# A change to a kernel

A Trainium2 kernel in raw Bass. Each change is traced through the code before it is run; then its result is given, and at the end why.

## The inputs

From the reference program:

~~~python
kernel_name = 'mk_gnn_preln_d1_gnn_r8_429d09'
_drawn_inputs = setup_inputs
def setup_inputs(seed: int=0):
    np.random.seed(seed)
    _w = jnp.asarray
    def _rec_inputs():
        import jax
        import jax.numpy as jnp
        _gk = jax.random.key(seed)
        x = -8.776e-05 + 1 * jax.random.normal(jax.random.fold_in(_gk, 1), (6250, 256), jnp.float32)
        _s = jax.random.randint(jax.random.fold_in(_gk, 2), (100000,), 0, 6250, jnp.int32)
        _d = jax.random.randint(jax.random.fold_in(_gk, 3), (100000,), 0, 6250, jnp.int32)
        _loop = jnp.arange(6250, dtype=jnp.int32)
        src = jnp.concatenate([_s, _d, _loop])
        dst = jnp.concatenate([_d, _s, _loop])
        _o = jnp.argsort(dst, stable=True)
        src = src[_o]
        dst = dst[_o]
        edge_type_8 = jax.random.randint(jax.random.fold_in(_gk, 12), (206250,), 0, 8, jnp.int32)
        return (x, src, dst, edge_type_8)
    x, src, dst, edge_type_8 = _rec_inputs()
    def _L0_gnn_setup():
        import jax, jax.numpy as jnp
        import numpy as np
        N_NODES = 2500
        N_EDGES = 80000
        D = 256
        N_RELS = 8
        N_BASES = 4
        LN_EPS = 1e-05
        key = jax.random.key(seed)
        ks = jax.random.split(key, 8)
        node_feats = jax.random.normal(ks[0], (N_NODES, D), dtype=jnp.float32)
        src = jax.random.randint(ks[1], (N_EDGES,), 0, N_NODES, dtype=jnp.int32)
        dst = jax.random.randint(ks[2], (N_EDGES,), 0, N_NODES, dtype=jnp.int32)
        edge_types = jax.random.randint(ks[3], (N_EDGES,), 0, N_RELS, dtype=jnp.int32)
        basis = jax.random.normal(ks[4], (N_BASES, D, D), dtype=jnp.float32) * (1.0 / np.sqrt(D))
        comp = jax.random.normal(ks[5], (N_RELS, N_BASES), dtype=jnp.float32) * (1.0 / np.sqrt(N_BASES))
        loop_w = jax.random.normal(ks[6], (D, D), dtype=jnp.float32) * (1.0 / np.sqrt(D))
        h_bias = jnp.zeros((D,), dtype=jnp.float32)
        ln_gamma = jnp.ones((D,), dtype=jnp.float32)
        ln_beta = jnp.zeros((D,), dtype=jnp.float32)
        return {'node_feats': node_feats, 'src': src, 'dst': dst, 'edge_types': edge_types, 'basis': basis, 'comp': comp, 'loop_w': loop_w, 'h_bias': h_bias, 'ln_gamma': ln_gamma, 'ln_beta': ln_beta}
    _L0_gnn_all = _L0_gnn_setup()
    _L0_gnn_in = {k: v for k, v in _L0_gnn_all.items() if k in ('basis', 'comp', 'loop_w', 'h_bias', 'ln_gamma', 'ln_beta')}
    del _L0_gnn_all
    return {'x': x, 'src': src, 'dst': dst, 'edge_type_8': edge_type_8, 'L0_gnn_basis': _L0_gnn_in['basis'], 'L0_gnn_comp': _L0_gnn_in['comp'], 'L0_gnn_loop_w': _L0_gnn_in['loop_w'], 'L0_gnn_h_bias': _L0_gnn_in['h_bias'], 'L0_gnn_ln_gamma': _L0_gnn_in['ln_gamma'], 'L0_gnn_ln_beta': _L0_gnn_in['ln_beta']}
def setup_inputs(seed=0):
    import zlib
    import numpy as np
    out = dict(_drawn_inputs(seed))
    spreads = {'L0_gnn_h_bias': (0.0, 0.567), 'L0_gnn_ln_gamma': (1.0, 0.2), 'L0_gnn_ln_beta': (0.0, 0.1)}
    factors = {}
    for name, (base, spread) in spreads.items():
        noise = np.random.default_rng([zlib.crc32(name.encode()), seed]).standard_normal(out[name].shape)
        drawn = base * np.exp(spread * noise) if base else spread * noise
        out[name] = jnp.asarray(drawn.astype(out[name].dtype))
    for name, factor in factors.items():
        out[name] = (out[name] * factor).astype(out[name].dtype)
    return out
~~~

## The kernel

This version passes the check below. Parts that the changes do not touch are left out, as marked.

~~~python
from contextlib import ExitStack
import numpy as np
import concourse.bass as bass
from concourse import mybir
F32 = mybir.dt.float32
I32 = mybir.dt.int32
U8 = mybir.dt.uint8
ALU = mybir.AluOpType
ACT = mybir.ActivationFunctionType
AX = mybir.AxisListType.X
P = 128
EPS = 1e-5
def build_rgcn(nc, x, src, dst, etype, basis, comp, loop_w, h_bias, ln_gamma, ln_beta, out):
    N, D = x.shape
    E = src.shape[0]
    NB = basis.shape[0]
    NR = comp.shape[0]
    HALVES = D // P
    KB = HALVES * NB
    GT = 6
    SG = 11
    WIN = 32
    STEP = 2 * P
    ST = SG * GT
    NG = -(-E // (GT * P))
    NT = NG * GT
    S_LAST = N // STEP
    LAST_G = NG - S_LAST * SG
    LAST_T = -(-E // P) - (NG - 1) * GT
    assert 0 < LAST_G <= SG and ST <= P
    AW = 2 * STEP + 2 * WIN
    SETTLED = 4
    SETTLED_LAST = 1
    APART = 3
    assert SETTLED_LAST == 1 and LAST_G > 3
    SP_TILE = (SG - 1, GT - 1)
    ROW_B = 4 * D
    LOADS = 32
    assert LAST_G < SG
    EB = -(-NT // P)
    FULL_T, REST_E = E // P, E % P
    MAIN_T = (FULL_T // P) * P
    REST_T = FULL_T - MAIN_T
    ROWS = N // P
    REST_N = N - ROWS * P
    CR = 6
    NCHUNK = ROWS // CR
    XS = 6
    assert ROWS % CR == 0 and NCHUNK > XS
    NPAIR = N // STEP
    assert N - NPAIR * STEP == REST_N
    AGG_ROWS = -(-(N + P) // P) * P
    DB = NB * D
    h_table = nc.dram_tensor("h_table", [N, D], F32, kind="Internal").ap()
    row_table = nc.dram_tensor("row_table", [S_LAST, P], I32, kind="Internal").ap()
    agg_table = nc.dram_tensor("agg_table", [AGG_ROWS, DB], F32, kind="Internal").ap()
    ctx = ExitStack()
    with ctx:
        def sb(name, shape, dt=F32):
            return ctx.enter_context(nc.sbuf_tensor(name, shape, dt))
        def ps(name, shape):
            return ctx.enter_context(nc.psum_tensor(name, shape, F32))
        def sem(name):
            return ctx.enter_context(nc.semaphore(name))
# ... lines 65 to 101 left out
        eps_sb = sb("eps_sb", [P, 1])
        rstd = [sb(f"rstd{i}", [P, CR]) for i in range(XS)]
        nmr = [sb(f"nmr{i}", [P, CR]) for i in range(XS)]
        bn_g = sb("bn_g", [P, GT, 6])
        mv_g = [sb(f"mv_g{i}", [P, GT, 2]) for i in range(2)]
        RS = 3
        rstd_g = [sb(f"rstd_g{i}", [P, GT]) for i in range(RS)]
        nmr_g = [sb(f"nmr_g{i}", [P, GT]) for i in range(RS)]
        src_now = sb("src_now", [P, ST], I32)
        row_at = sb("row_at", [S_LAST, P], I32)
        row_now = sb("row_now", [1, P], I32)
        gath = sb("gath", [P, SG, GT, D])
        gath_b = gath[:, :, :, :].bitcast(U8)
        h_bytes = h_table.rearrange("n d -> (n d)").bitcast(U8)
        typ_is = sb("typ_is", [P, ST, NR])
        typ_comp = typ_comp_mem[:, :].rearrange("p (t b r) -> p t b r", b=NB, r=NR)
        here = sb("here", [P, GT, WIN])
        MS = 3
        M = sb("M", [P, MS, GT, NB, WIN])
        SLOTS = range(3)
        REST = 2
        PAIR = ((0, P), (1, P))
        LAST_TILES = PAIR + ((REST, REST_N),)
# ... lines 125 to 153 left out
        at = 512
# ... lines 155 to 177 left out
        s_h = sem("s_h")
        s_hd = [sem(f"s_hd{i}") for i in range(XS)]
        s_hr = sem("s_hr")
        s_first = sem("s_first")
        s_chk = sem("s_chk")
        s_cnt = sem("s_cnt")
        s_flag = sem("s_flag")
        held = sem("held")
        s_stage = sem("s_stage")
        s_gath = [sem(f"s_gath{j}") for j in range(SG)]
        s_rsrc = sem("s_rsrc")
        s_rscale = sem("s_rscale")
        s_rtab = sem("s_rtab")
        s_rnow = sem("s_rnow")
        s_row = sem("s_row")
        s_bn_g = sem("s_bn_g")
        s_std_g = sem("s_std_g")
        s_ps = sem("s_ps")
        s_rows = sem("s_rows")
        s_coef = sem("s_coef")
        s_here = sem("s_here")
        s_M = sem("s_M")
        s_agg = sem("s_agg")
        s_flush = sem("s_flush")
        s_shift = sem("s_shift")
# ... lines 203 to 223 left out
        g_aT = sem("g_aT")
        g_aTc = sem("g_aTc")
        block = ctx.enter_context(nc.Block())
        def hold(eng, semaphore, value):
            eng.wait_ge(semaphore, value)
            eng.sem_inc(held, 1)
        def tiles_in(groups, j):
            return LAST_T if groups < SG and j == groups - 1 else GT
        def pool_tiles(groups, j):
            return tiles_in(groups, j) - (groups == SG and j == SP_TILE[0])
        def gathered(groups, s, j):
            if groups == SG or j == SP_TILE[0]:
                return s * (16 * pool_tiles(SG, j)) + 16 * GT
            return s * (16 * pool_tiles(SG, j)) + 16 * (GT - pool_tiles(SG, j) + tiles_in(groups, j))
        def last_of(q):
            return 0 if q == REST else S_LAST - 1
        def first_rows_in(eng):
            for j in range(SG):
                eng.wait_ge(s_gath[j], 16 * GT)
        def bn_steps(i):
            return 0 if i == 0 else 4 * i - 2
        pads = (0, N - 1, NR)
        x_rows = x[0:ROWS * P, :].rearrange("(p r) d -> p r d", p=P)
        h_rows = h_table[0:ROWS * P, :].rearrange("(p r) d -> p r d", p=P)
        SRC, DST, TYP = range(3)
        PARTS = ((SRC, 0, 1), (DST, 0, EB), (SRC, 1, EB), (TYP, 0, EB))
        G_BATCH = 4
# ... lines 251 to 254 left out
        def tr_bank(i):
            return (p_wide[:, 0:512], p_wide[:, 512:1024], p_sum[0][:, :], p_sum[1][:, :])[i % 4]
        def sp_load_nt(sp, q, row, rows):
            sp.dma_start(x_nt[q][0:rows, :], x[bass.ds(row, rows), :]).then_inc(s_ld[q], 16)
            sp.dma_start(h_nt[q][0:rows, :], h_table[bass.ds(row, rows), :]).then_inc(s_ld[q], 16)
        def sp_store_nt(sp, q, k, row, rows):
            sp.wait_ge(s_res[q], k + 1)
            sp.dma_start(out[bass.ds(row, rows), :], y_nt[q][0:rows, :]).then_inc(s_out[q], 16)
        def sp_node_tiles(sp, k, row, tiles, sums=None):
            for i, (q, rows) in enumerate(tiles):
                if sums is not None:
                    sums(q, row + i * P, rows)
                sp_load_nt(sp, q, row + i * P, rows)
            for i, (q, rows) in enumerate(tiles):
                sp_store_nt(sp, q, k, row + i * P, rows)
            for q, rows in tiles:
                hold(sp, s_out[q], k * 16 + 16)
        @block.sync
        def _(sp):
            def load_list(n, a, b0):
                sp.dma_start(raw[n][:, b0:MAIN_T // P, :],
                             a[b0 * P * P:MAIN_T * P].rearrange("(b t e) -> t b e", t=P, e=P)).then_inc(s_raw[n], 16)
                sp.wait_ge(s_pad, n + 1)
                if REST_T:
                    sp.dma_start(raw[n][0:REST_T, EB - 1, :],
                                 a[MAIN_T * P:FULL_T * P].rearrange("(t e) -> t e", e=P)).then_inc(s_raw[n], 16)
                if REST_E:
                    sp.dma_start(raw[n][REST_T:REST_T + 1, EB - 1, 0:REST_E],
                                 a[FULL_T * P:E].rearrange("(t e) -> t e", t=1)).then_inc(s_raw[n], 16)
            def load_x(c):
                if c >= XS:
                    sp.wait_ge(s_hd[c % XS], 16 * (c // XS))
                sp.dma_start(xc[c % XS][:, :, :], x_rows[:, c * CR:(c + 1) * CR, :]).then_inc(s_x[c % XS], 16)
            sp.dma_start(raw[SRC][:, 0, :], src[0:P * P].rearrange("(t e) -> t e", e=P)).then_inc(s_src0, 16)
            sp.dma_start(xr[:, :], x[ROWS * P:N, :]).then_inc(s_xr, 16)
            load_x(0)
            load_list(DST, dst, 0)
            load_x(1)
            load_x(2)
            load_list(SRC, src, 1)
            load_list(TYP, etype, 0)
            sp.dma_start(comp_sb[:, :, :].rearrange("p r b -> p (r b)"),
                         comp.rearrange("r b -> (r b)").partition_broadcast(P)).then_inc(s_comp, 16)
            sp.dma_start(row_at[:, :], src[0:S_LAST * ST * P].rearrange("(s t e) -> s t e", t=ST, e=P)[
                :, SP_TILE[0] * GT + SP_TILE[1], :]).then_inc(s_rsrc, 16)
            for c in range(3, NCHUNK):
                load_x(c)
            for to, what in ((basis_sb[:, :, :, :], basis.rearrange("b (h p) o -> p b h o", p=P)),
                             (loop_sb[:, :, :], loop_w.rearrange("(h p) o -> p h o", p=P)),
                             (bias_sb[:, :], h_bias.partition_broadcast(P)),
                             (gamma_sb[:, :], ln_gamma.partition_broadcast(P)),
                             (beta_sb[:, :], ln_beta.partition_broadcast(P))):
                sp.dma_start(to, what).then_inc(s_par, 16)
            sp.wait_ge(s_rscale, 1)
            sp.dma_start(row_table[:, :], row_at[:, :]).then_inc(s_rtab, 16)
            sp.wait_ge(s_flag, 1)
            windows = sp.value_load(flag_i[0:1, 0:1], min_val=0, max_val=1)
            for i in range(XS):
                sp.wait_ge(s_hd[i], 16 * len(range(i, NCHUNK, XS)))
            sp.wait_ge(s_hr, 16)
            def list_rows(s):
                sp.dma_start(row_now[0:1, :], row_table[bass.ds(s, 1), :]).then_inc(s_rnow, 16)
            def fetch_rows(s):
                hold(sp, s_rnow, s * 16)
                hold(sp, s_agg, s * SG)
                j, t = SP_TILE
                for p0 in range(0, P, LOADS):
                    _, at = nc.values_load_multi_w_load_instructions(
                        row_now[0:1, p0:p0 + LOADS], engines=[mybir.EngineType.SP], min_val=0,
                        max_val=(N - 1) * ROW_B,
                        skip_runtime_bounds_check_because="the copy that uses it checks its own bounds")
                    for i in range(LOADS):
                        p = p0 + i
                        sp.dma_start(gath_b[p:p + 1, j, t, :],
                                     h_bytes[bass.ds(at[i], ROW_B)].rearrange("(a e) -> a e", a=1)
                                     ).then_inc(s_row, 16)
            with sp.If(windows):
                sp_load_nt(sp, REST, NPAIR * STEP, REST_N)
                sp.wait_ge(s_rtab, 16)
                with sp.Fori(1, S_LAST) as s:
                    list_rows(s)
                    for q, rows in PAIR:
                        sp_load_nt(sp, q, s * STEP - STEP + q * P, rows)
                    fetch_rows(s)
                    for q, rows in PAIR:
                        sp_store_nt(sp, q, s - 1, s * STEP - STEP + q * P, rows)
                    for q, rows in PAIR:
                        hold(sp, s_out[q], s * 16)
                sp_node_tiles(sp, S_LAST - 1, (S_LAST - 1) * STEP, PAIR)
                sp_store_nt(sp, REST, 0, NPAIR * STEP, REST_N)
            with sp.Else():
                sp.wait_ge(g_zeroed, 1)
                sp.dma_start(agg_table.rearrange("(j p) c -> p j c", p=P),
                             g_zero.unsqueeze(1).to_broadcast([P, AGG_ROWS // P, DB])).then_inc(g_clear, 16)
                sp.wait_ge(g_added, 16 * NT)
                def load_sums(q, row, rows):
                    sp.dma_start(agg_nt[q][0:rows, :], agg_table[bass.ds(row, rows), :]).then_inc(g_ld[q], 16)
                with sp.Fori(0, NPAIR) as i:
                    sp_node_tiles(sp, i, i * STEP, PAIR, load_sums)
# ... lines 354 to 358 left out
        def _(pool):
            pool.memset(ident[:, :], 0.0).then_inc(s_const, 1)
            pool.memset(ones[:, :], 1.0).then_inc(s_const, 1)
            pool.wait_ge(s_const, 2)
            pool.affine_select(out=ident[:, :], in_=ident[:, :], compare_op=ALU.not_equal, fill=1.0,
                               base=0, pattern=[[-1, P]], channel_multiplier=1).then_inc(s_const, 1)
            pool.memset(eps_sb[:, :], EPS).then_inc(s_eps, 1)
            for n in (DST, SRC, TYP):
                pool.memset(raw[n][:, EB - 1, :], pads[n]).then_inc(s_pad, 1)
            pool.affine_select(out=below[:, :], in_=ones[:, :], compare_op=ALU.is_gt, fill=0.0,
                               base=0, pattern=[[-1, P]], channel_multiplier=1)
            pool.iota(iota_i[:, 0:WIN], pattern=[[1, WIN]], base=0, channel_multiplier=0)
            pool.iota(waste_i[:, :], pattern=[[0, 1]], base=N, channel_multiplier=1).then_inc(s_const, 1)
            pool.wait_ge(s_const, 4)
            pool.tensor_copy(iota_win[:, :], iota_i[:, 0:WIN])
            pool.tensor_copy(iota_rel[:, :], iota_i[:, 0:NR])
            pool.tensor_copy(waste[:, :], waste_i[:, :]).then_inc(s_const, 1)
            pool.wait_ge(s_const, 5)
            pool.iota(iota_i[:, :], pattern=[[-STEP, S_LAST + 1], [0, SG]], base=STEP, channel_multiplier=0)
            pool.memset(least[:, :, 0:SETTLED_LAST], 0.0)
            pool.memset(least[:, 0:S_LAST, SETTLED_LAST:SETTLED], 0.0)
            pool.memset(least[:, S_LAST, SETTLED_LAST:SG], float(STEP))
            pool.memset(least[:, 0:S_LAST, SETTLED:SG], float(STEP)).then_inc(s_const, 1)
            def gather(table, to, index, semaphore):
                pool.indirect_dma_start(to, None, table,
                                        bass.IndirectOffsetOnAxis(ap=index, axis=0)).then_inc(semaphore, 16)
            pool.wait_ge(s_stage, 2)
            for j in range(SG):
                for t in range(GT):
                    gather(x, gath[:, j, t, :], src_now[:, j * GT + t:j * GT + t + 1], s_gath[j])
            pool.wait_ge(s_flag, 1)
            windows = pool.value_load(flag_i[0:1, 0:1], min_val=0, max_val=1)
            for i in range(XS):
                pool.wait_ge(s_hd[i], 16 * len(range(i, NCHUNK, XS)))
            pool.wait_ge(s_hr, 16)
            def superstep(s, groups):
                for j in range(groups):
                    hold(pool, s_agg, (s - 1) * SG + j + 1)
                    if j == 0 or j == GT:
                        hold(pool, s_stage, s * 2 + (1 if j == 0 else 2))
                    for t in range(pool_tiles(groups, j)):
                        gather(h_table, gath[:, j, t, :], src_now[:, j * GT + t:j * GT + t + 1], s_gath[j])
            with pool.If(windows):
                with pool.Fori(1, S_LAST) as s:
                    superstep(s, SG)
                superstep(S_LAST, LAST_G)
            with pool.Else():
                first_rows_in(pool)
                pool.wait_ge(g_clear, 16)
                with pool.Fori(0, NT) as k:
                    hold(pool, g_staged, k + 1)
                    gather(h_table, g_rows, g_src, g_gath)
                    hold(pool, g_copied, k + 1)
                    pool.indirect_dma_start(
                        agg_table, bass.IndirectOffsetOnAxis(ap=g_dst_i, axis=0), g_sums, None,
                        compute_op=ALU.add).then_inc(g_added, 16)
        def pe_transpose_h(pe, q, k, rows):
            hold(pe, s_ld[q], (k + 1) * 32)
            for half in range(HALVES):
                last = nc.tensor.transpose(p_out[q][:, D + half * P:D + half * P + rows],
                                           h_nt[q][0:rows, half * P:(half + 1) * P], ident[0:rows, 0:rows])
            last.then_inc(s_hT[q], 1)
        def pe_node_tile_h(pe, q, k, rows):
            hold(pe, s_hTc[q], k + 1)
            nc.tensor.matmul(p_out[q][0:rows, 0:D], ones[0:1, 0:rows], bias_sb[0:1, :], start=True, stop=False)
            for half in range(HALVES):
                nc.tensor.matmul(p_out[q][0:rows, 0:D], hT_nt[q][:, half, 0:rows], loop_sb[:, half, :],
                                 start=False, stop=False)
        def pe_node_tile_sums(pe, q, rows, sums):
            for half in range(HALVES):
                for b in range(NB):
                    last = nc.tensor.matmul(p_out[q][0:rows, 0:D], sums(half, b), basis_sb[:, b, half, :],
                                            start=False, stop=(half == HALVES - 1 and b == NB - 1))
            last.then_inc(s_mm[q], 1)
        @block.tensor
        def _(pe):
# ... lines 435 to 454 left out
            pe.wait_ge(s_par, 16 * 5)
            def acc_tile(at, rows):
                return lambda half, b: acc[:, half * NB + b, at:at + rows]
            def group(s, j, groups):
                g = s * SG + j
                tiles = tiles_in(groups, j)
                if isinstance(s, int) and s == 0:
                    pe.wait_ge(s_rows, j + 1)
                else:
                    hold(pe, s_gath[j], gathered(groups, s, j))
                    if groups == SG and j == SP_TILE[0]:
                        hold(pe, s_row, s * (16 * P))
                free = g - 1 if j < 2 else g - 2
                if not (isinstance(s, int) and s == 0 and j < MS):
                    hold(pe, s_flush, free)
                pe.wait_ge(s_M, g + 1)
                for half in range(HALVES):
                    for t in range(tiles):
                        last = nc.tensor.matmul(p_sum[j % MS][:, half * P:(half + 1) * P],
                                                gath[:, j, t, half * P:(half + 1) * P],
                                                M[:, j % MS, t, :, :].rearrange("p b w -> p (b w)"),
                                                start=(t == 0), stop=(t == tiles - 1))
                last.then_inc(s_agg, 1)
            def superstep(s, groups):
                first = isinstance(s, int) and s == 0
                for j in range(groups):
                    group(s, j, groups)
                    if groups < SG and j == 0:
                        for q, rows in LAST_TILES:
                            pe_transpose_h(pe, q, last_of(q), rows)
                    for q in range(0 if first or groups < SG else 2):
                        if j == SETTLED + q * APART - 1:
                            pe_transpose_h(pe, q, s - 1, P)
                        if j == SETTLED + q * APART:
                            pe_node_tile_h(pe, q, s - 1, P)
                            hold(pe, s_flush, s * SG + SETTLED)
                            pe_node_tile_sums(pe, q, P, acc_tile(q * P, P))
                    if groups < SG and j < len(LAST_TILES):
                        q, rows = LAST_TILES[j]
                        pe_node_tile_h(pe, q, last_of(q), rows)
                        if q != REST:
                            hold(pe, s_flush, s * SG + SETTLED_LAST)
                            pe_node_tile_sums(pe, q, rows, acc_tile(q * P, rows))
# ... lines 498 to 514 left out
                def node_tile(q, k, n, rows):
                    pe_transpose_h(pe, q, k, rows)
                    hold(pe, g_ld[q], k * 16 + 16)
                    for c in range(KB):
                        last = nc.tensor.transpose(p_wide[:, c * P:c * P + rows],
                                                   agg_nt[q][0:rows, c * P:(c + 1) * P], ident[0:rows, 0:rows])
                    last.then_inc(g_aT, 1)
                    hold(pe, g_aTc, n + 1)
                    pe_node_tile_h(pe, q, k, rows)
                    pe_node_tile_sums(pe, q, rows, lambda half, b: aggT_nt[q][
                        :, (b * HALVES + half) * P:(b * HALVES + half) * P + rows])
# ... lines 526 to 530 left out
        def act_copy_h(act, q, k, rows):
            act.wait_ge(s_hT[q], k + 1)
            nc.scalar.copy(hT_nt[q][:, :, 0:rows],
                           p_out[q][:, D:2 * D].rearrange("p (h r) -> p h r", h=HALVES)[:, :, 0:rows]
                           ).then_inc(s_hTc[q], 1)
        def act_gelu(act, q, k, rows):
            act.wait_ge(s_z[q], k * 2 + 1)
            nc.scalar.activation(z_nt[q][0:rows, :], z_nt[q][0:rows, :], ACT.Gelu).then_inc(s_gelu[q], 1)
            act.wait_ge(s_nrm[q], k * 5 + 2)
            nc.scalar.activation(rstd_nt[q][0:rows, :], mv_nt[q][0:rows, 1:2], ACT.Sqrt,
                                 bias=eps_sb[0:rows, :]).then_inc(s_nrm[q], 1)
        def act_affine(act, q, k, rows):
            act.wait_ge(s_nrm[q], k * 5 + 5)
            nc.scalar.activation(y_nt[q][0:rows, :], z_nt[q][0:rows, :], ACT.Identity,
                                 bias=nmr_nt[q][0:rows, :], scale=rstd_nt[q][0:rows, :]).then_inc(s_aff[q], 1)
        @block.scalar
        def _(act):
            def relu_chunk(buf, rows, r, slot, done):
                for i in range(r):
                    last = nc.scalar.activation(buf[0:rows, i, :], buf[0:rows, i, :], ACT.Relu,
                                                bias=nmr[slot][0:rows, i:i + 1], scale=rstd[slot][0:rows, i:i + 1])
                last.then_inc(s_h, 1)
                act.wait_ge(s_h, done)
            def as_float(part):
                n, b0, b1 = PARTS[part]
                if part == 0:
                    act.wait_ge(s_src0, 16)
                else:
                    act.wait_ge(s_raw[n], 16 * (1 + bool(REST_T) + bool(REST_E)))
                nc.scalar.copy(rawf[n][:, b0:b1, :], raw[n][:, b0:b1, :]).then_inc(s_flt, 1)
            def std_chunk(i):
                rows, r = (REST_N, 1) if i == 0 else (P, CR)
                act.wait_ge(s_bn, bn_steps(i) + 2)
                nc.scalar.activation(rstd[(i - 1) % XS][0:rows, 0:r], mv[i % 2][0:rows, 0:r, 1], ACT.Sqrt,
                                     bias=eps_sb[0:rows, :]).then_inc(s_std, 1)
            as_float(0)
            act.wait_ge(s_tr, 1)
            nc.scalar.copy(src_now[:, :], tr_bank(0)[:, 0:ST]).then_inc(s_stage, 2)
            nc.scalar.copy(srcT[:, 0:P], tr_bank(0)[:, 0:P]).then_inc(s_trc0, 1)
            act.wait_ge(s_eps, 1)
            std_chunk(0)
            for i in range(NCHUNK + 1):
# ... lines 573 to 577 left out
                if i == 0:
                    relu_chunk(xr[:, :].rearrange("p (r d) -> p r d", r=1), REST_N, 1, XS - 1, 1)
                    act.dma_start(h_table[ROWS * P:N, :], xr[:, :]).then_inc(s_hr, 16)
                else:
                    slot = (i - 1) % XS
                    relu_chunk(xc[slot], P, CR, slot, i + 1)
                    act.dma_start(h_rows[:, (i - 1) * CR:i * CR, :], xc[slot][:, :, :]).then_inc(s_hd[slot], 16)
                if i < 3:
                    as_float(i + 1)
            def std_group(j):
                if j >= RS:
                    act.wait_ge(s_rows, j - RS + 1)
                act.wait_ge(s_bn_g, bn_steps(j) + 2)
                nc.scalar.activation(rstd_g[j % RS][:, :], mv_g[j % 2][:, :, 1], ACT.Sqrt,
                                     bias=eps_sb[:, :]).then_inc(s_std_g, 1)
# ... lines 593 to 599 left out
            def stage(s, j0, j1):
                c0, n = j0 * GT, (j1 - j0) * GT
                nc.scalar.copy(src_now[:, c0:c0 + n], srcT[:, bass.ds(s * ST + c0, n)]).then_inc(s_stage, 1)
            def shift(s):
                if not (isinstance(s, int) and s == 0):
                    hold(act, s_mm[0], s)
                    hold(act, s_mm[1], s)
                act.wait_ge(s_flush, s * SG + SG)
                nc.scalar.copy(acc[:, :, 0:STEP], acc[:, :, STEP:2 * STEP]).then_inc(s_shift, 1)
                act.wait_ge(s_shift, s * 3 + 4)
                nc.scalar.copy(acc[:, :, STEP:AW - STEP], acc[:, :, 2 * STEP:AW]).then_inc(s_shift, 1)
            def superstep(s, after):
                for j in range(GT):
                    hold(act, s_gath[j], gathered(SG, s, j))
                stage(s + 1, 0, min(GT, after))
                act_copy_h(act, 0, s - 1, P)
                act_gelu(act, 0, s - 1, P)
                act_affine(act, 0, s - 1, P)
                act_copy_h(act, 1, s - 1, P)
                act_gelu(act, 1, s - 1, P)
                act_affine(act, 1, s - 1, P)
                if after > GT:
                    for j in range(GT, SG):
                        hold(act, s_gath[j], gathered(SG, s, j))
                    stage(s + 1, GT, after)
                shift(s)
            def first_superstep():
                for j in range(GT):
                    act.wait_ge(s_gath[j], 16 * GT)
                stage(1, 0, GT)
                for j in range(SG):
                    if j + 1 < SG:
                        if j:
                            std_group(j + 1)
                        act.wait_ge(s_bn_g, bn_steps(j + 1) + 4)
                    else:
                        act.wait_ge(s_bn_g, bn_steps(j) + 6)
                    for t in range(GT):
                        last = nc.scalar.activation(gath[:, j, t, :], gath[:, j, t, :], ACT.Relu,
                                                    bias=nmr_g[j % RS][:, t:t + 1], scale=rstd_g[j % RS][:, t:t + 1])
                    last.then_inc(s_rows, 1)
                    if j == GT:
                        for i in range(GT, SG):
                            act.wait_ge(s_gath[i], 16 * GT)
                        stage(1, GT, SG)
            with act.If(windows):
                first_superstep()
                shift(0)
                with act.Fori(1, S_LAST - 1) as s:
                    superstep(s, SG)
                superstep(S_LAST - 1, LAST_G)
                for q, rows in LAST_TILES:
                    act_copy_h(act, q, last_of(q), rows)
                for q, rows in LAST_TILES:
                    act_gelu(act, q, last_of(q), rows)
                    act_affine(act, q, last_of(q), rows)
            with act.Else():
                first_rows_in(act)
                nc.scalar.copy(g_src, srcT[:, 0:1]).then_inc(g_staged, 1)
                with act.Fori(0, NT) as k:
                    act.wait_ge(g_mm, k + 1)
                    for i in range(2):
                        last = nc.scalar.copy(g_sums[:, i * 512:(i + 1) * 512], p_wide[:, i * 512:(i + 1) * 512])
                    last.then_inc(g_copied, 1)
                    nc.scalar.copy(g_src, srcT[:, bass.ds(k + 1, 1)]).then_inc(g_staged, 1)
                def node_tile(q, k, n, rows):
                    act_copy_h(act, q, k, rows)
                    act.wait_ge(g_aT, n + 1)
                    nc.scalar.copy(aggT_nt[q].rearrange("p (c r) -> p c r", c=KB)[:, :, 0:rows],
                                   p_wide[:, :].rearrange("p (c r) -> p c r", c=KB)[:, :, 0:rows]).then_inc(g_aTc, 1)
                    act_gelu(act, q, k, rows)
                    act_affine(act, q, k, rows)
# ... lines 672 to 675 left out
        def dve_sum(dve, q, k, rows, beta):
            hold(dve, s_ld[q], k * 32 + 32)
            dve.wait_ge(s_mm[q], k + 1)
            nc.vector.tensor_tensor(z_nt[q][0:rows, :], p_out[q][0:rows, 0:D], h_nt[q][0:rows, :],
                                    ALU.add).then_inc(s_z[q], 1)
            nc.vector.tensor_tensor(p_out[q][0:rows, D:2 * D], x_nt[q][0:rows, :], beta[0:rows, :],
                                    ALU.add).then_inc(s_z[q], 1)
        def dve_norm(dve, q, k, rows):
            dve.wait_ge(s_gelu[q], k + 1)
            nc.vector.bn_stats(bn_nt[q][0:rows, :], z_nt[q][0:rows, :]).then_inc(s_nrm[q], 1)
            hold(dve, s_nrm[q], k * 5 + 1)
            nc.vector.bn_aggr(mv_nt[q][0:rows, :], bn_nt[q][0:rows, :]).then_inc(s_nrm[q], 1)
            dve.wait_ge(s_nrm[q], k * 5 + 3)
            nc.vector.reciprocal(rstd_nt[q][0:rows, :], rstd_nt[q][0:rows, :]).then_inc(s_nrm[q], 1)
            dve.wait_ge(s_nrm[q], k * 5 + 4)
            nc.vector.scalar_tensor_tensor(out=nmr_nt[q][0:rows, :], in0=mv_nt[q][0:rows, 0:1], scalar=-1.0,
                                           in1=rstd_nt[q][0:rows, :], op0=ALU.mult, op1=ALU.mult
                                           ).then_inc(s_nrm[q], 1)
        def dve_result(dve, q, k, rows, gamma):
            y = y_nt[q][0:rows, :]
            dve.wait_ge(s_aff[q], k * 2 + 1)
            nc.vector.tensor_tensor(y, y, gamma[0:rows, :], ALU.mult).then_inc(s_aff[q], 1)
            hold(dve, s_z[q], k * 2 + 2)
            dve.wait_ge(s_aff[q], k * 2 + 2)
            nc.vector.tensor_tensor(y, y, p_out[q][0:rows, D:2 * D], ALU.add).then_inc(s_res[q], 1)
        @block.vector
        def _(dve):
            def statistics(i, steps, bn, mv, rows, r, data):
                if i:
                    dve.wait_ge(steps, bn_steps(i))
                for n in range(r):
                    last = nc.vector.bn_stats(bn[0:rows, n, :], data[0:rows, n, :])
                last.then_inc(steps, 1)
                dve.wait_ge(steps, bn_steps(i) + 1)
                for n in range(r):
                    last = nc.vector.bn_aggr(mv[i % 2][0:rows, n, :], bn[0:rows, n, :])
                last.then_inc(steps, 1)
            def scales(i, steps, done, std, inv, nmr, mv, rows, r):
                dve.wait_ge(std, i + 1)
                nc.vector.reciprocal(inv[0:rows, 0:r], inv[0:rows, 0:r]).then_inc(steps, 1)
                dve.wait_ge(steps, done + 1)
                nc.vector.scalar_tensor_tensor(out=nmr[0:rows, 0:r], in0=mv[i % 2][0:rows, 0:r, 0], scalar=-1.0,
                                               in1=inv[0:rows, 0:r], op0=ALU.mult, op1=ALU.mult).then_inc(steps, 1)
            def scale_chunk(i, done):
                rows, r = (REST_N, 1) if i == 0 else (P, CR)
                slot = (i - 1) % XS
                scales(i, s_bn, done, s_std, rstd[slot], nmr[slot], mv, rows, r)
            def copy_batches(first, last):
                for i in range(first, last + 1):
                    part, n, b0, nb = batches[i]
                    dve.wait_ge(s_tr, i + 1)
                    nc.vector.tensor_copy(listT[n][:, b0 * P:(b0 + nb) * P],
                                          tr_bank(i)[:, 0:nb * P]).then_inc(s_trc, 1)
# ... lines 729 to 768 left out
            def row_statistics(j):
                dve.wait_ge(s_gath[j], 16 * GT)
                statistics(j, s_bn_g, bn_g, mv_g, P, GT, gath[:, j, :, :])
            def row_scales(j, done):
                scales(j, s_bn_g, done, s_std_g, rstd_g[j % RS], nmr_g[j % RS], mv_g, P, GT)
            def find_windows():
# ... lines 775 to 791 left out
                nc.vector.tensor_scalar(okay[:, 0:1], lim[:, 0:1], 0.0, None, ALU.is_ge)
                nc.vector.tensor_scalar(okay[:, 1:2], lim[:, 1:2], float(WIN - 1), None, ALU.is_le)
                nc.vector.tensor_scalar(okay[:, 2:3], lim[:, 2:3], 0.0, None, ALU.is_ge)
                nc.vector.tensor_scalar(okay[:, 3:4], lim[:, 3:4], float(AW - WIN), None, ALU.is_le).then_inc(s_chk, 1)
                for n in range(3):
                    dve.wait_ge(s_chk, 4 + n)
                    nc.vector.tensor_tensor(okay[:, 0:1], okay[:, 0:1], okay[:, n + 1:n + 2], ALU.mult).then_inc(s_chk, 1)
            def set_flag():
                dve.wait_ge(s_cnt, 1)
                nc.vector.tensor_scalar(flag_i[:, :], p_out[0][0:1, 0:1], float(P), None, ALU.is_ge).then_inc(s_flag, 1)
            def scale_rows():
                dve.wait_ge(s_rsrc, 16)
                nc.vector.tensor_scalar(row_at[:, :], row_at[:, :], float(ROW_B), None, ALU.mult).then_inc(s_rscale, 1)
            for c in range(NCHUNK):
                dve.wait_ge(s_x[c % XS], 16 * (c // XS + 1))
                statistics(c + 1, s_bn, bn, mv, P, CR, xc[c % XS])
                scale_chunk(c, bn_steps(c + 1) + 2)
                if c == 1:
                    copy_batches(ends[0] + 1, ends[1])
                if c == 2:
                    find_windows()
                if c == 3:
# ... lines 814 to 819 left out
            dve.wait_ge(s_comp, 16)
            dve.wait_ge(s_trc, len(batches) - 1)
            for to, what in ((w_win, iota_win[:, :]), (w_rel, iota_rel[:, :]), (w_comp, comp_b)):
                nc.vector.tensor_copy(to, what).then_inc(s_ps, 1)
# ... lines 824 to 838 left out
            def flush(s, j, off):
                g = s * SG + j
                if j == 0:
                    hold(dve, s_shift, s * 3 + 3)
                if not (isinstance(s, int) and s == 0 and j == 0):
                    hold(dve, s_flush, g)
                dve.wait_ge(s_agg, g + 1)
                window = acc[:, :, bass.ds(off, WIN)]
                nc.vector.tensor_tensor(window, window,
                                        p_sum[j % MS][:, 0:KB * WIN].rearrange("p (c w) -> p c w", c=KB),
                                        ALU.add).then_inc(s_flush, 1)
            def superstep(s, groups):
                first = isinstance(s, int) and s == 0
                _, off = nc.values_load_multi_w_load_instructions(
                    offs_i[0:1, bass.ds(s * SG, groups)], engines=[mybir.EngineType.DVE],
                    min_val=0, max_val=AW - WIN)
                for j in range(groups):
                    if first and 0 < j:
                        if j + 2 < SG:
                            row_statistics(j + 2)
                        if j + 1 < SG:
                            row_scales(j + 1, bn_steps(min(j + 2, SG - 1)) + (2 if j + 2 < SG else 4))
                        flush(s, j - 1, off[j - 1])
                    if j + 2 < groups:
                        make_M(s, j + 2)
                    elif groups == SG and j == SG - 2:
                        coefficients(s + 1)
                    if first and j == SG - 1:
                        make_M(s + 1, 0)
                        flush(s, j, off[j])
                    if not first:
                        flush(s, j, off[j])
                        if groups == SG and j == SG - 2:
                            make_M(s + 1, 0)
                    if groups == SG and j == SG - 1:
                        make_M(s + 1, 1)
                    for q in range(0 if first or groups < SG else 2):
                        if j == SETTLED + q * APART + 1:
                            dve_sum(dve, q, s - 1, P, w_beta)
                        if j == SETTLED + q * APART + 2:
                            dve_norm(dve, q, s - 1, P)
                            dve_result(dve, q, s - 1, P, w_gamma)
                    if groups < SG and j in (1, 2):
                        dve_sum(dve, j - 1, s - 1, P, w_beta)
                        dve_norm(dve, j - 1, s - 1, P)
                        dve_result(dve, j - 1, s - 1, P, w_gamma)
                if groups < SG:
                    return
                dve.wait_ge(s_shift, s * 3 + 5)
                nc.vector.memset(acc[:, :, AW - STEP:AW], 0.0).then_inc(s_shift, 1)
# ... lines 889 to 896 left out
            with dve.Else():
                first_rows_in(dve)
                nc.vector.memset(g_zero, 0.0).then_inc(g_zeroed, 1)
                with dve.Fori(0, NT) as k:
                    nc.vector.tensor_copy(g_dst[:, :], dstT[:, bass.ds(k, 1)])
                    nc.vector.tensor_copy(g_wide, dstT[:, bass.ds(k, 1)].to_broadcast([P, P])).then_inc(g_wid, 1)
                    nc.vector.tensor_tensor(g_ti, typT[:, bass.ds(k, 1)].to_broadcast([P, NR]), iota_rel[:, :],
                                            ALU.is_equal).then_inc(g_mk, 1)
                    dve.wait_ge(g_mk, k * 9 + 1)
                    nc.vector.tensor_tensor(g_tc, g_ti.unsqueeze(1).to_broadcast([P, NB, NR]), comp_b,
                                            ALU.mult).then_inc(g_mk, 1)
                    dve.wait_ge(g_mk, k * 9 + 2)
                    nc.vector.tensor_reduce(g_coef[:, :], g_tc, AX, ALU.add).then_inc(g_mk, 1)
# ... lines 910 to 913 left out
                    dve.wait_ge(g_mk, k * 9 + 4)
                    nc.vector.tensor_tensor(g_prev, g_same, below[:, :], ALU.mult).then_inc(g_mk, 1)
                    dve.wait_ge(g_mk, k * 9 + 5)
                    nc.vector.tensor_reduce(g_first[:, 0:1], g_prev, AX, ALU.max)
                    nc.vector.tensor_tensor(g_first[:, 1:2], waste[:, :], g_dst[:, :], ALU.subtract).then_inc(g_mk, 1)
                    dve.wait_ge(g_mk, k * 9 + 6)
                    nc.vector.tensor_tensor(g_first[:, 0:1], g_first[:, 0:1], g_first[:, 1:2], ALU.mult).then_inc(g_mk, 1)
                    dve.wait_ge(g_mk, k * 9 + 7)
                    nc.vector.tensor_tensor(g_dst_i, g_first[:, 0:1], g_dst[:, :], ALU.add).then_inc(g_mk, 1)
# ... lines 923 to 926 left out
                def node_tile(q, k, rows):
                    dve_sum(dve, q, k, rows, beta_sb)
                    dve_norm(dve, q, k, rows)
                    dve_result(dve, q, k, rows, gamma_sb)
# ... lines 931 to 934 left out
_INS = ["x", "src", "dst", "edge_type_8", "L0_gnn_basis", "L0_gnn_comp", "L0_gnn_loop_w", "L0_gnn_h_bias",
        "L0_gnn_ln_gamma", "L0_gnn_ln_beta"]
def kernel(**inputs):
# ... lines 938 to 943 left out
    for name in _INS:
        a = _np.ascontiguousarray(inputs[name])
        arrays[f"in_{name}"] = a
        args.append(nc.dram_tensor(f"in_{name}", a.shape, _mybir.dt.from_np(a.dtype), kind="ExternalInput").ap())
    shape = inputs["x"].shape
    args.append(nc.dram_tensor("out_0", shape, _mybir.dt.from_np(_np.dtype("float32")), kind="ExternalOutput").ap())
# ... lines 950 to 953 left out
~~~

## The check

Each version is built for the chip and then run in the instruction-level simulator with its race detector on. The run must end, and the outputs must be finite and agree with the reference within bounds. A version can fail by a data race, a semaphore race, a deadlock, NaN or inf, wrong values, a read of memory that it has not written, or a refusal by the build. The simulator fills memory that was never written with NaN and refuses most reads of bytes that still belong to an earlier tile.

## Change 1, to the kernel above

~~~diff
--- before.py
+++ after.py
@@ -34,6 +34,8 @@
     APART = 3
     assert SETTLED_LAST == 1 and LAST_G > 3
     SP_TILE = (SG - 1, GT - 1)
+    ACT_TILE = (SG - 2, GT - 1)
+    ROW_TILES = (SP_TILE, ACT_TILE)
     ROW_B = 4 * D
     LOADS = 32
     assert LAST_G < SG
@@ -52,7 +54,7 @@
     AGG_ROWS = -(-(N + P) // P) * P
     DB = NB * D
     h_table = nc.dram_tensor("h_table", [N, D], F32, kind="Internal").ap()
-    row_table = nc.dram_tensor("row_table", [S_LAST, P], I32, kind="Internal").ap()
+    row_table = nc.dram_tensor("row_table", [S_LAST, len(ROW_TILES) * P], I32, kind="Internal").ap()
     agg_table = nc.dram_tensor("agg_table", [AGG_ROWS, DB], F32, kind="Internal").ap()
     ctx = ExitStack()
     with ctx:
@@ -108,8 +110,8 @@
         rstd_g = [sb(f"rstd_g{i}", [P, GT]) for i in range(RS)]
         nmr_g = [sb(f"nmr_g{i}", [P, GT]) for i in range(RS)]
         src_now = sb("src_now", [P, ST], I32)
-        row_at = sb("row_at", [S_LAST, P], I32)
-        row_now = sb("row_now", [1, P], I32)
+        row_at = sb("row_at", [S_LAST, len(ROW_TILES), P], I32)
+        row_now = [sb(f"row_now{n}", [1, P], I32) for n in range(len(ROW_TILES))]
         gath = sb("gath", [P, SG, GT, D])
         gath_b = gath[:, :, :, :].bitcast(U8)
         h_bytes = h_table.rearrange("n d -> (n d)").bitcast(U8)
@@ -188,8 +190,8 @@
         s_rsrc = sem("s_rsrc")
         s_rscale = sem("s_rscale")
         s_rtab = sem("s_rtab")
-        s_rnow = sem("s_rnow")
-        s_row = sem("s_row")
+        s_rnow = [sem(f"s_rnow{n}") for n in range(len(ROW_TILES))]
+        s_row = [sem(f"s_row{n}") for n in range(len(ROW_TILES))]
         s_bn_g = sem("s_bn_g")
         s_std_g = sem("s_std_g")
         s_ps = sem("s_ps")
@@ -230,11 +232,10 @@
         def tiles_in(groups, j):
             return LAST_T if groups < SG and j == groups - 1 else GT
         def pool_tiles(groups, j):
-            return tiles_in(groups, j) - (groups == SG and j == SP_TILE[0])
+            return tiles_in(groups, j) - len([1 for jr, _ in ROW_TILES if groups == SG and j == jr])
         def gathered(groups, s, j):
-            if groups == SG or j == SP_TILE[0]:
-                return s * (16 * pool_tiles(SG, j)) + 16 * GT
-            return s * (16 * pool_tiles(SG, j)) + 16 * (GT - pool_tiles(SG, j) + tiles_in(groups, j))
+            first = 16 * (GT - pool_tiles(SG, j))
+            return s * (16 * pool_tiles(SG, j)) + (first + 16 * pool_tiles(groups, j))
         def last_of(q):
             return 0 if q == REST else S_LAST - 1
         def first_rows_in(eng):
@@ -269,6 +270,19 @@
                 sp_store_nt(sp, q, k, row + i * P, rows)
             for q, rows in tiles:
                 hold(sp, s_out[q], k * 16 + 16)
+        def list_rows(eng, n, s):
+            eng.dma_start(row_now[n][0:1, :], row_table[bass.ds(s, 1), n * P:(n + 1) * P]).then_inc(s_rnow[n], 16)
+        def fetch_rows(eng, kind, n, p_from, p_to):
+            j, t = ROW_TILES[n]
+            for p0 in range(p_from, p_to, LOADS):
+                _, at = nc.values_load_multi_w_load_instructions(
+                    row_now[n][0:1, p0:p0 + LOADS], engines=[kind], min_val=0, max_val=(N - 1) * ROW_B,
+                    skip_runtime_bounds_check_because="the copy that uses it checks its own bounds")
+                for i in range(LOADS):
+                    p = p0 + i
+                    eng.dma_start(gath_b[p:p + 1, j, t, :],
+                                  h_bytes[bass.ds(at[i], ROW_B)].rearrange("(a e) -> a e", a=1)
+                                  ).then_inc(s_row[n], 16)
         @block.sync
         def _(sp):
             def load_list(n, a, b0):
@@ -295,8 +309,9 @@
             load_list(TYP, etype, 0)
             sp.dma_start(comp_sb[:, :, :].rearrange("p r b -> p (r b)"),
                          comp.rearrange("r b -> (r b)").partition_broadcast(P)).then_inc(s_comp, 16)
-            sp.dma_start(row_at[:, :], src[0:S_LAST * ST * P].rearrange("(s t e) -> s t e", t=ST, e=P)[
-                :, SP_TILE[0] * GT + SP_TILE[1], :]).then_inc(s_rsrc, 16)
+            for n, (j, t) in enumerate(ROW_TILES):
+                sp.dma_start(row_at[:, n, :], src[0:S_LAST * ST * P].rearrange("(s t e) -> s t e", t=ST, e=P)[
+                    :, j * GT + t, :]).then_inc(s_rsrc, 16)
             for c in range(3, NCHUNK):
                 load_x(c)
             for to, what in ((basis_sb[:, :, :, :], basis.rearrange("b (h p) o -> p b h o", p=P)),
@@ -306,36 +321,22 @@
                              (beta_sb[:, :], ln_beta.partition_broadcast(P))):
                 sp.dma_start(to, what).then_inc(s_par, 16)
             sp.wait_ge(s_rscale, 1)
-            sp.dma_start(row_table[:, :], row_at[:, :]).then_inc(s_rtab, 16)
+            sp.dma_start(row_table[:, :], row_at[:, :, :].rearrange("s n e -> s (n e)")).then_inc(s_rtab, 16)
             sp.wait_ge(s_flag, 1)
             windows = sp.value_load(flag_i[0:1, 0:1], min_val=0, max_val=1)
             for i in range(XS):
                 sp.wait_ge(s_hd[i], 16 * len(range(i, NCHUNK, XS)))
             sp.wait_ge(s_hr, 16)
-            def list_rows(s):
-                sp.dma_start(row_now[0:1, :], row_table[bass.ds(s, 1), :]).then_inc(s_rnow, 16)
-            def fetch_rows(s):
-                hold(sp, s_rnow, s * 16)
-                hold(sp, s_agg, s * SG)
-                j, t = SP_TILE
-                for p0 in range(0, P, LOADS):
-                    _, at = nc.values_load_multi_w_load_instructions(
-                        row_now[0:1, p0:p0 + LOADS], engines=[mybir.EngineType.SP], min_val=0,
-                        max_val=(N - 1) * ROW_B,
-                        skip_runtime_bounds_check_because="the copy that uses it checks its own bounds")
-                    for i in range(LOADS):
-                        p = p0 + i
-                        sp.dma_start(gath_b[p:p + 1, j, t, :],
-                                     h_bytes[bass.ds(at[i], ROW_B)].rearrange("(a e) -> a e", a=1)
-                                     ).then_inc(s_row, 16)
             with sp.If(windows):
                 sp_load_nt(sp, REST, NPAIR * STEP, REST_N)
                 sp.wait_ge(s_rtab, 16)
                 with sp.Fori(1, S_LAST) as s:
-                    list_rows(s)
+                    list_rows(sp, 0, s)
                     for q, rows in PAIR:
                         sp_load_nt(sp, q, s * STEP - STEP + q * P, rows)
-                    fetch_rows(s)
+                    hold(sp, s_rnow[0], s * 16)
+                    hold(sp, s_agg, s * SG)
+                    fetch_rows(sp, mybir.EngineType.SP, 0, 0, P)
                     for q, rows in PAIR:
                         sp_store_nt(sp, q, s - 1, s * STEP - STEP + q * P, rows)
                     for q, rows in PAIR:
@@ -462,8 +463,9 @@
                     pe.wait_ge(s_rows, j + 1)
                 else:
                     hold(pe, s_gath[j], gathered(groups, s, j))
-                    if groups == SG and j == SP_TILE[0]:
-                        hold(pe, s_row, s * (16 * P))
+                    for n, (jr, _) in enumerate(ROW_TILES):
+                        if groups == SG and j == jr:
+                            hold(pe, s_row[n], s * (16 * P))
                 free = g - 1 if j < 2 else g - 2
                 if not (isinstance(s, int) and s == 0 and j < MS):
                     hold(pe, s_flush, free)
@@ -609,15 +611,20 @@
                 act.wait_ge(s_shift, s * 3 + 4)
                 nc.scalar.copy(acc[:, :, STEP:AW - STEP], acc[:, :, 2 * STEP:AW]).then_inc(s_shift, 1)
             def superstep(s, after):
+                list_rows(act, 1, s)
+                hold(act, s_rnow[1], s * 16)
+                fetch_rows(act, mybir.EngineType.Activation, 1, 0, P // 2)
                 for j in range(GT):
                     hold(act, s_gath[j], gathered(SG, s, j))
                 stage(s + 1, 0, min(GT, after))
                 act_copy_h(act, 0, s - 1, P)
                 act_gelu(act, 0, s - 1, P)
                 act_affine(act, 0, s - 1, P)
+                fetch_rows(act, mybir.EngineType.Activation, 1, P // 2, P * 3 // 4)
                 act_copy_h(act, 1, s - 1, P)
                 act_gelu(act, 1, s - 1, P)
                 act_affine(act, 1, s - 1, P)
+                fetch_rows(act, mybir.EngineType.Activation, 1, P * 3 // 4, P)
                 if after > GT:
                     for j in range(GT, SG):
                         hold(act, s_gath[j], gathered(SG, s, j))
@@ -643,6 +650,7 @@
                             act.wait_ge(s_gath[i], 16 * GT)
                         stage(1, GT, SG)
             with act.If(windows):
+                act.wait_ge(s_rtab, 16)
                 first_superstep()
                 shift(0)
                 with act.Fori(1, S_LAST - 1) as s:
@@ -800,8 +808,8 @@
                 dve.wait_ge(s_cnt, 1)
                 nc.vector.tensor_scalar(flag_i[:, :], p_out[0][0:1, 0:1], float(P), None, ALU.is_ge).then_inc(s_flag, 1)
             def scale_rows():
-                dve.wait_ge(s_rsrc, 16)
-                nc.vector.tensor_scalar(row_at[:, :], row_at[:, :], float(ROW_B), None, ALU.mult).then_inc(s_rscale, 1)
+                dve.wait_ge(s_rsrc, 16 * len(ROW_TILES))
+                nc.vector.tensor_scalar(row_at[:, :, :], row_at[:, :, :], float(ROW_B), None, ALU.mult).then_inc(s_rscale, 1)
             for c in range(NCHUNK):
                 dve.wait_ge(s_x[c % XS], 16 * (c // XS + 1))
                 statistics(c + 1, s_bn, bn, mv, P, CR, xc[c % XS])
~~~

### Trace

Step 1. Hunks in order.
- `ACT_TILE = (SG - 2, GT - 1)` = (9, 5). `ROW_TILES` = ((10, 5), (9, 5)).
- `row_table` widens to [24, 256]. `row_at` becomes [24, 2, 128] and `row_now` two [1, 128] tensors.
- `s_rnow` and `s_row` become lists of two semaphores.
- `pool_tiles` and `gathered` now cover j = 9 as well as j = 10.
- `list_rows` and `fetch_rows` become general helpers with an engine argument. They touch `row_now[n]`, `gath_b[p, j, t]` and `h_bytes`.
- SP loads two parts of `row_at`, stores both, and fetches only n = 0.
- PE waits `s_row[n]` at j = 10 and j = 9.
- ACT's `superstep` gains `list_rows`, a hold, and three `fetch_rows` pieces: rows 0-63, 64-95, 96-127. ACT waits `s_rtab` once.
- DVE's `scale_rows` waits 32 and scales both parts.

Step 2. Constants. E = 206250 and GT*P = 768, so NG = 269. S_LAST = 6250 // 256 = 24, LAST_G = 269 - 264 = 5, LAST_T = 1612 - 1608 = 4. The ACT `Fori(1, 23)` and then `superstep(23, 5)` give s = 1..23. PE's looped full supersteps use the same s, so each has a fetch.

Step 3. Table. The source slice ends at 24*66*128 = 202752, below E. `s_rsrc` gets two increments of 16 and DVE waits 32, the full count. The largest product is 6249*1024 = 6398976, below 2^24, so the fp32 computation inside VectorE is exact. `row_at` viewed as `s (n e)` matches the columns `n * P:(n + 1) * P`. SP stores after `s_rscale`. Both SP and ACT wait `s_rtab` at 16 before reading `row_table`. Closed.

Step 4. Gather counts. At j = 9, full groups, `pool_tiles` = 5. `gathered` = 80s + 16 + 80 = 80s + 96. The first superstep gives 96 and each later one 80, so s = 1 gives 176 and s = 23 gives 1936. These agree. At j = 4 in the last superstep (s = 24), `first` = 0 and the value is 96*24 + 64 = 2368, which is what the old formula gave. Closed.

Step 5. Does ACT overwrite `gath[:, 9, 5, :]` while PE still reads it? ACT has no hold on `s_agg`. Before `superstep(s)` it ran `shift(s-1)`, which waits `s_flush` at (s-1)*11 + 11 = 11s. `flush` on DVE waits `s_agg` at g + 1 before it increments. So for s = 1, `s_flush` = 11 implies that PE finished groups 0..10. The wait in `shift` closes this.

Step 6. Is `row_now[1]` reused safely? The register loads at the end of superstep s-1 precede the next `list_rows` on ACT, with the `s_flush` wait of `shift` between. `hold(act, s_rnow[1], s * 16)` has one DMA per trip: 16 at s = 1, 368 at s = 23. Closed on the printed lines.

Step 7. Are the `h_table` rows written before ACT reads them? SP and Pool each wait all `s_hd[i]` and `s_hr`. ACT issued those stores itself, but no printed ACT line waits for them. The Trainium skill's DMA page, "Two DMAs through the same engine are not ordered", says that queue order is no substitute for the completion semaphore. The `s_flush` wait leads back to gathers of `x`, not to `s_hd`, through the printed lines. Lines 573-577, 593-599 and 824-838 are left out and could carry such a wait. This is a possible data race, not an established one.

Step 8. Can ACT issue all 128 rows before PE needs them? PE at group 9 of superstep 1 has `hold(pe, s_row[1], s * (16 * P))` = 2048, all 128 rows. Nothing in superstep 0 increments `s_row[1]`. ACT's first pieces give 64*16 = 1024 and then 96*16 = 1536. The last 32 rows come after `act_affine(act, 1, s - 1, P)`.

Step 9. The second piece first. It follows node tile q = 0. DVE issues `dve_sum` for q = 0 at j = 4 + 1 = 5 and `dve_norm` at j = 6. PE transposes q = 0 at j = 3 and sums at j = 4. None of that needs group 9, so ACT reaches rows 64-95. Closed.

Step 10. Node tile q = 1. PE transposes at j = 4 + 3 - 1 = 6 and sums at j = 7. DVE's `dve_sum` comes at j = 8. So `act_copy_h(act, 1, 0, P)` passes, and the Gelu passes on `s_z[1]` = 1. Next, `act_gelu` waits `s_nrm[q], k * 5 + 2`, which is 2 for k = 0. Those two increments come from `bn_stats` and `bn_aggr` in `dve_norm`, at j == SETTLED + q*APART + 2 = 4 + 3 + 2 = 9.

Step 11. Where does that stand in DVE's trip j = 9? With `first` false, `flush(s, j, off[j])` comes before the `for q` loop that holds `dve_norm`. That flush waits `s_agg` at g + 1 = 11 + 9 + 1 = 21, so PE must have finished group 9 of superstep 1. PE cannot start that group's matmuls until `s_row[1]` reaches 2048.

Step 12. The cycle is closed:
- PE group 9 waits for ACT's rows 96-127, with `s_row[1]` at 1536.
- ACT waits at `s_nrm[1]` >= 2 before those rows.
- DVE waits at `s_agg` >= 21, in front of the `dve_norm` that raises `s_nrm[1]`.

No other printed engine increments `s_row[1]`; SP fetches n = 0 only. VectorE's instruction stream follows program order, so `dve_norm` cannot overtake the flush. With the tile at j = 10 the same code would be free, because DVE's norm at j = 9 needs only group 9. Group 9 itself is one too early. This does not depend on timing.

Step 13. Is the windows branch the one taken? `find_windows` is partly left out. The edge list is sorted by `dst` and the window path is the main one, so `flag_i` = 1 is expected. The other branch has no change in its loop.

Step 14. Remaining places. The destination `gath_b` is SBUF and the source DRAM, plain byte copies issued from ACT, which are legal HWDGE copies. Growth is 512 B for `row_at` and 512 B for the second `row_now`; the total cannot be formed from the printed lines.

Step 15. Ranking. The hang at s = 1 follows from printed lines on every schedule: PE at group 9, DVE at flush 9, ACT inside `act_gelu` of q = 1. The `h_table` read of step 7 would come earlier in time but depends on unseen lines. The forecast is a deadlock in the first looped superstep, with a data race on `h_table` as the lesser alternative.

Verdict before the run: it deadlocks (chance of passing: 3 in 100).

### Result

The version failed with a data race.

~~~text
RaceCondition: Single-core race (core 0)
READ(h_table) without proper synchronization with prior op WRITE(h_table) that updates s_hd0 to 32, but this READ only waited on s_hd0 >= 16. Both are SDMA packets (numbered per (queue, engine) ring, over the whole run, in the order their producers registered them): prior is packets on HWDGE queue of Activation (qActDynamicHW) engines 0,1,2,3,4,5,6,7,8,9,10,11,12,13,14,15 (#7 on engine 0); current is packets on HWDGE queue of Activation (qActDynamicHW) engines 0 (#10 on engine 0): the two DMAs spray these bytes over their engines differently (or the simulator does not know which engine moves w [cut]
Prior Instruction I-2140 : ACT DMACopy wait:S[s_h]>=8 out=[dt.float32@h_table_set+9216:[[12288, 128], [1, 1536]]] in=[dt.float32@xc0_set:[[1536, 128], [1, 1536]]] queue=qActDynamicHW mode=Copy oob_is_err=True cce_op=AluOpType.bypass single_packet=False ant_dge_precooked=True  update:S[s_hd0]+=16
Current Instruction I-2370 : ACT DMACopy out=[dt.uint8@gath_set+60416:[[67584, 1], [1, 1024]], R64[Activation_bcreg0_lo:Activation_bcreg0_hi]] in=[dt.uint8@h_table_set:R[Activation_tmp_load_row_now1_2305][[1024, 1], [1, 1024]], R64[Activation_bcreg0_lo:Activation_bcreg0_hi]] queue=qActDynamicHW mode=Copy oob_is_err=True cce_op=AluOpType.bypass single_packet=False ant_dge_precooked=True  update:S[s_row1]+=16
~~~

## Trying a fix

Step 7 found it: ACT's row copy I-2370 reads `h_table` having waited only `s_hd0 >= 16`, while ACT's store I-2140 raises it to 32. ACT needs every `s_hd` and `s_hr` in full. Step 12's cycle, still hidden behind this, is mended by moving the last fetch.

~~~diff
--- before.py
+++ after.py
@@ -623,7 +623,7 @@
                 fetch_rows(act, mybir.EngineType.Activation, 1, P // 2, P * 3 // 4)
                 act_copy_h(act, 1, s - 1, P)
+                fetch_rows(act, mybir.EngineType.Activation, 1, P * 3 // 4, P)
                 act_gelu(act, 1, s - 1, P)
                 act_affine(act, 1, s - 1, P)
-                fetch_rows(act, mybir.EngineType.Activation, 1, P * 3 // 4, P)
                 if after > GT:
                     for j in range(GT, SG):
@@ -652,4 +652,7 @@
             with act.If(windows):
                 act.wait_ge(s_rtab, 16)
+                for i in range(XS):
+                    act.wait_ge(s_hd[i], 16 * len(range(i, NCHUNK, XS)))
+                act.wait_ge(s_hr, 16)
                 first_superstep()
                 shift(0)
~~~

With NCHUNK = 8 and XS = 6 the waits are 32 for slots 0 and 1, 16 for the others and for `s_hr`; ACT issued all those stores earlier. The last 32 rows now need only PE's transpose at j = 6, so `s_row[1]` reaches 2048 before group 9. No count or space changes. The remaining risk is a fault in ACT's looped loads or in left-out lines. Chance of passing: 85 in 100.

The patched version passed the check.

The run confirms that the two hunks together pass (simulator only, not run on a chip). The waits cure the race, but before `first_superstep()` they give up its overlap with the last stores; after `shift(0)` would do. The waits without the moved fetch were never run, so no run shows that the deadlock was there; its cure rests on the printed lines. "need only PE's transpose at j = 6" is false: ACT also passes `act_affine(act, 0, s - 1, P)` first, fed by DVE's `dve_norm` at j = 6.

## Why change 1 failed

The deciding rule is in the Trainium skill's DMA page: two DMAs on one queue or engine are not ordered, and only the full completion semaphore shows that data landed. That holds for ACT's own stores too. In the earlier passing kernel only SP and Pool read `h_table`, behind waits on every `s_hd[i]` and `s_hr`. On a chip nothing guarantees fresh rows; the long gap of superstep 0 may hide it (not run).

The trace in hindsight. Step 7 had the race in hand, then called it "a possible data race, not an established one", and step 15 ranked it below the deadlock while granting that it "would come earlier in time". SP and Pool print explicit waits on `s_hd` before their reads. The diff gives the new reader, ACT, only `act.wait_ge(s_rtab, 16)` and `hold(act, s_rnow[1], s * 16)`, neither of which stands for the last stores, and the printed old ACT code had no `h_table` read that would need such a wait. One sentence of step 7 is false: the `s_flush` wait does lead back to `s_hd` in part. DVE flushes only after its chunk loop, which waits for the loads of chunks 6 and 7, and SP issues those in `load_x` behind `s_hd[0]` and `s_hd[1]` at 16. Of these two slots it covers only the first store of each, which fits the message's `s_hd0 >= 16`; the second raises the count to 32 and stays open. Weighing that and the order in time favoured the data race as the forecast.

The deadlock of steps 10 to 12 recounts correctly on the printed lines. It is a second fault that no run showed, since the race stopped the simulator first. The patched version does not have it: the last 32 rows are issued before `act_gelu` of q = 1, so they no longer wait for `dve_norm` at j = 9.

To carry over. When a change gives an engine its first read of a DRAM table, look for a path from that engine, by its own wait or through other engines, to the full completion count of every store whose bytes it may read, even stores it issued itself. If two faults are found, the one whose access comes first in time is the likelier report.
